# Gated context-sigmoid mixing layer followed by group-limited top-6 mixture of experts

A Trainium2 kernel in raw Bass, and a series of changes to it. Each change is traced through the code, then its result is given.

The kernel first mixes a normalised `x` with a sigmoid map built from `ctx`, then normalises again, scores the experts and picks six per token. DVE and Pool sort the chosen token–expert pairs into `TILES` tiles of 128 rows, one expert per tile, with token numbers in `slots_dram`. The shared experts, two for these inputs (`SH` = 2), run first over `UNITS` steps; then a ring of four slots handles the routed tiles: Pool gathers rows into `xg`, PE transposes and multiplies, ACT and DVE evacuate PSUM, and Pool scatter-adds `y` into `sums_dram`. SP finally loads the sums, DVE adds them to `xs`, and SP stores the result. Every engine runs its own stream, and counted semaphores such as `s_xT`, `s_wt`, `s_yc`, `s_gath` and `s_add` order the streams.

## The inputs

The reference program's inputs, by name, type and shape:

~~~text
x: float32 [4, 256, 256]
ctx_512: float32 [4, 256, 64]
g_xattn: float32 [1]
g_ffn: float32 [1]
L0_xattn_W: float32 [1, 128]
L0_xattn_b: float32 [1]
L0_ffn_w_router: float32 [256, 32]
L0_ffn_corr_bias: float32 [32]
L0_ffn_gate_w: float32 [32, 256, 176]
L0_ffn_up_w: float32 [32, 256, 176]
L0_ffn_down_w: float32 [32, 176, 256]
L0_ffn_sh_gate_w: float32 [256, 352]
L0_ffn_sh_up_w: float32 [256, 352]
L0_ffn_sh_down_w: float32 [352, 256]
~~~

## The kernel

This version passes the check below.

~~~python
from contextlib import ExitStack
import concourse.bass as bass
from concourse import mybir
F32 = mybir.dt.float32
BF16 = mybir.dt.bfloat16
I32 = mybir.dt.int32
ALU = mybir.AluOpType
ACT = mybir.ActivationFunctionType
P = 128
P_ASEM = 0.6
EPS = 1e-5
TOPK = 6
GROUPS = 8
TOPK_GROUPS = 4
RING = 4
ABSENT = -3.0e38
CHOSEN = 3.0e38
BARRED = -1.0e30
def gated_xattn_moe(nc, x, ctx, g_xattn, g_ffn, w_adj, b_adj, w_router, corr_bias, gate_w, up_w, down_w,
                    sh_gate_w, sh_up_w, sh_down_w, out):
    B, N, H = x.shape
    D = ctx.shape[2]
    E, _, M = gate_w.shape
    T = B * N
    J = T // P
    HALVES = N // P
    K = H // P
    M2 = M - P
    SH = sh_gate_w.shape[1] // M
    PER = E // GROUPS
    PAIRS = T * TOPK
    TILES = (PAIRS - E) // P + E
    TILES += -TILES % RING
    ROW = H + E
    UNITS = J * SH
    with ExitStack() as stack:
        def sb(name, shape, dt=F32):
            return stack.enter_context(nc.sbuf_tensor(name, shape, dt))
        def bank(name):
            return stack.enter_context(nc.psum_tensor(name, [P, 512], F32))
        def sem(name):
            return stack.enter_context(nc.semaphore(name))
        rows_dram = nc.dram_tensor("rows_dram", [T + P, ROW], F32, kind="Internal").ap()
        slots_dram = nc.dram_tensor("slots_dram", [P * TILES, 1], I32, kind="Internal").ap()
        sums_dram = [nc.dram_tensor(f"sum{i}_dram", [T + P, H], F32, kind="Internal").ap() for i in range(RING)]
        wgu = sb("wgu", [P, E, K, 2 * M])
        wd0 = sb("wd0", [P, E, H])
        wd1 = sb("wd1", [M2, E, H])
        sgu = sb("sgu", [P, SH, K, 2 * M])
        sd0 = sb("sd0", [P, SH, H])
        sd1 = sb("sd1", [M2, SH, H])
        xs = sb("xs", [P, J, H])
        xn = sb("xn", [P, J, H])
        xnT = sb("xnT", [P, K, T])
        ctxT = xnT[0:D, 0, :]
        ident = sb("ident", [P, P])
        before = sb("before", [P, P], BF16)
        ones = sb("ones", [P, P], BF16)
        zeros = sb("zeros", [P, ROW])
        pad_ids = sb("pad_ids", [P, TILES], I32)
        tok_ids = sb("tok_ids", [P, J], I32)
        part_i = sb("part_i", [P, 1], I32)
        part_f = sb("part_f", [P, 1])
        wij = sb("wij", [D, 2])
        wj_wide = sb("wj_wide", [D, P])
        badj = sb("badj", [P, 1])
        gates = sb("gates", [P, 2])
        tg = sb("tg", [P, 2])
        kx = sb("kx", [P, 2])
        cb = sb("cb", [P, E])
        wr = sb("wr", [P, K, E])
        stats = sb("stats", [P, J, 6])
        mv = sb("mv", [P, J, 2])
        rstd = sb("rstd", [P, J])
        power = sb("power", [P, J])
        xa = sb("xa", [P, J])
        xc = sb("xc", [P, J])
        sib = sb("sib", [P, J])
        scores = sb("scores", [P, J, E])
        gkey = sb("gkey", [P, J, GROUPS + 8 - TOPK_GROUPS])
        gmark = sb("gmark", [P, J, GROUPS + 8 - TOPK_GROUPS])
        best = sb("best", [P, J, 8])
        key = sb("key", [P, J, E + 8 - TOPK])
        mark = sb("mark", [P, J, E + 8 - TOPK])
        chosen = sb("chosen", [P, J, E])
        chosen_b = sb("chosen_b", [P, J, E], BF16)
        comb = sb("comb", [P, J, E])
        cnt_i = sb("cnt_i", [P, 2, E], I32)
        ntile = sb("ntile", [P, E])
        tend = sb("tend", [P, E])
        tbase = sb("tbase", [P, E])
        zero_e = sb("zero_e", [P, E])
        slot_i = sb("slot_i", [P, J, 8], I32)
        past = sb("past", [P, E])
        tile_e = sb("tile_e", [P, 1])
        experts = sb("experts", [1, P], I32)
        slot_ids = sb("slot_ids", [P, TILES], I32)
        idx = sb("idx", [P, 2 * RING], I32)
        wt = sb("wt", [P, RING])
        sg = sb("sg", [P, 2, M])
        h = sb("h", [P, 2, M])
        hT = sb("hT", [P, 2, 2, P])
        y = sb("y", [P, RING, H])
        xn_flat = xn[:, :, :].rearrange("p j c -> p (j c)")
        xg = xn_flat[:, 0:RING * ROW].rearrange("p (s c) -> p s c", s=RING)
        xT = xn_flat[:, RING * ROW:RING * ROW + 2 * H].rearrange("p (s k t) -> p s k t", s=2, k=K)
        wide = [xnT[:, :, :].rearrange("p k t -> p (k t)")] + [
            wgu[:, a:a + 3, :, :].rearrange("p e k m -> p (e k m)")[:, 0:J * H] for a in (0, 3)]
        sums = [xn[:, :, :]] + [w.rearrange("p (j c) -> p j c", c=H) for w in wide]
        ctx_sb = y[:, 0:2, :].rearrange("p a (b d) -> p (a b) d", d=D)
        sig, mix = y[:, 0:2, :], y[:, 2:4, :]
        sfc = y[:, 0, :].rearrange("p (j e) -> p j e", e=E)
        pos_i, pos_t, pos_q = (y[:, i, :].bitcast(I32).rearrange("p (j e) -> p j e", e=E) for i in (1, 2, 3))
        pair = chosen[:, :, :].rearrange("p j e -> p (j e)").rearrange("p (a b) -> p a b", a=4)
        pX = [bank(f"pX{i}") for i in range(2)]
        pG = [bank(f"pG{i}") for i in range(2)]
        pH = [bank(f"pH{i}") for i in range(2)]
        pY = [bank(f"pY{i}") for i in range(2)]
        xn_banks = [pX[0], pX[1], pY[0], pY[1]]
        pos_bank, count_bank, expert_bank = pH[0], pG[0], pG[1]
        s_x, s_ctx, s_small, s_wr = sem("s_x"), sem("s_ctx"), sem("s_small"), sem("s_wr")
        s_shw, s_expw = sem("s_shw"), sem("s_expw")
        s_const, s_clear = sem("s_const"), sem("s_clear")
        s_dve = sem("s_dve")
        s_pool = sem("s_pool")
        s_tanh, s_ctxT, s_ctxTc, s_wide, s_sj, s_sib = (sem(n) for n in
            ("s_tanh", "s_ctxT", "s_ctxTc", "s_wide", "s_sj", "s_sib"))
        s_var, s_rstd, s_sig, s_x1 = sem("s_var"), sem("s_rstd"), sem("s_sig"), sem("s_x1")
        s_xn, s_xnT, s_xnTc, s_logit, s_score = (sem(n) for n in ("s_xn", "s_xnT", "s_xnTc", "s_logit", "s_score"))
        s_chosen, s_comb, s_pos, s_slot, s_tile_e, s_eT, s_experts = (sem(n) for n in
            ("s_chosen", "s_comb", "s_pos", "s_slot", "s_tile_e", "s_eT", "s_experts"))
        s_rows, s_pads, s_scat, s_ids = sem("s_rows"), sem("s_pads"), sem("s_scat"), sem("s_ids")
        s_gu, s_silu, s_h, s_hT, s_hTc, s_y, s_yc = (sem(n) for n in
            ("s_gu", "s_silu", "s_h", "s_hT", "s_hTc", "s_y", "s_yc"))
        s_xT, s_xTc, s_wt, s_idx = sem("s_xT"), sem("s_xTc"), sem("s_wt"), sem("s_idx")
        s_go = sem("s_go")
        s_gath = [sem(f"s_gath{i}") for i in range(RING)]
        s_add = [sem(f"s_add{i}") for i in range(RING)]
        s_sums = [sem(f"s_sums{b}") for b in range(B)]
        s_fin, s_out = sem("s_fin"), sem("s_out")
        x_rows = x.rearrange("b (h p) c -> p (b h) c", p=P)
        out_rows = out.rearrange("b (h p) c -> p (b h) c", p=P)
        block = stack.enter_context(nc.Block())
        @block.sync
        def _(sp):
            sp.dma_start(ctx_sb, ctx.rearrange("b (h p) d -> p (b h) d", p=P)).then_inc(s_ctx, 16)
            for b in range(B):
                sp.dma_start(xs[:, b * HALVES:(b + 1) * HALVES, :],
                             x_rows[:, b * HALVES:(b + 1) * HALVES, :]).then_inc(s_x, 16)
            sp.dma_start(wr[:, :, :], w_router.rearrange("(k p) e -> p k e", p=P)).then_inc(s_wr, 16)
            for s in range(SH):
                cols = slice(s * M, (s + 1) * M)
                sp.dma_start(sgu[:, s, :, 0:M], sh_gate_w[:, cols].rearrange("(k p) m -> p k m", p=P)).then_inc(s_shw, 16)
                sp.dma_start(sgu[:, s, :, M:2 * M], sh_up_w[:, cols].rearrange("(k p) m -> p k m", p=P)).then_inc(s_shw, 16)
                sp.dma_start(sd0[:, s, :], sh_down_w[s * M:s * M + P, :]).then_inc(s_shw, 16)
                sp.dma_start(sd1[:, s, :], sh_down_w[s * M + P:(s + 1) * M, :]).then_inc(s_shw, 16)
            for e in range(E):
                sp.dma_start(wgu[:, e, :, 0:M], gate_w[e].rearrange("(k p) m -> p k m", p=P)).then_inc(s_expw, 16)
                sp.dma_start(wgu[:, e, :, M:2 * M], up_w[e].rearrange("(k p) m -> p k m", p=P)).then_inc(s_expw, 16)
            for e in range(0, E, 8):
                sp.dma_start(wd0[:, e:e + 8, :], down_w[e:e + 8, 0:P, :].rearrange("e p c -> p e c")).then_inc(s_expw, 16)
                sp.dma_start(wd1[:, e:e + 8, :], down_w[e:e + 8, P:M, :].rearrange("e p c -> p e c")).then_inc(s_expw, 16)
            for s in range(RING):
                sp.wait_ge(s_add[s], 16 * (TILES // RING))
            for b in range(B):
                js = slice(b * HALVES, (b + 1) * HALVES)
                for i, into in enumerate(sums):
                    sp.dma_start(into[:, js, :], sums_dram[i][0:T, :].rearrange("(j p) c -> p j c", p=P)[:, js, :]).then_inc(s_sums[b], 16)
            for b in range(B):
                sp.wait_ge(s_fin, b + 1)
                sp.dma_start(out_rows[:, b * HALVES:(b + 1) * HALVES, :],
                             xs[:, b * HALVES:(b + 1) * HALVES, :]).then_inc(s_out, 16)
            sp.wait_ge(s_out, 16 * B)
        @block.gpsimd
        def _(pool):
            made = [0]
            def chain(ins):
                made[0] += 1
                ins.then_inc(s_pool, 1)
                pool.wait_ge(s_pool, made[0])
            chain(pool.memset(ident[:, :], 0.0))
            pool.affine_select(out=ident[:, :], in_=ident[:, :], compare_op=ALU.not_equal, fill=1.0,
                               base=0, pattern=[[-1, P]], channel_multiplier=1).then_inc(s_const, 1)
            pool.memset(power[:, :], -0.5)
            pool.memset(ones[:, :], 1.0).then_inc(s_const, 1)
            chain(pool.memset(before[:, :], 0.0))
            chain(pool.affine_select(out=before[:, :], in_=before[:, :], compare_op=ALU.is_ge, fill=1.0,
                                     base=0, pattern=[[-1, P]], channel_multiplier=1))
            pool.iota(part_i[:, :], pattern=[[0, 1]], base=0, channel_multiplier=1).then_inc(s_const, 1)
            pool.iota(tok_ids[:, :], pattern=[[P, J]], base=0, channel_multiplier=1)
            chain(pool.iota(pad_ids[:, :], pattern=[[0, TILES]], base=T, channel_multiplier=1))
            pool.dma_start(slots_dram.rearrange("(p t) o -> p (t o)", p=P), pad_ids[:, :]).then_inc(s_pads, 16)
            chain(pool.memset(zeros[:, :], 0.0))
            pool.dma_start(rows_dram[T:T + P, :], zeros[:, :]).then_inc(s_clear, 16)
            for s in range(RING):
                pool.dma_start(sums_dram[s].rearrange("(j p) c -> p j c", p=P),
                               zeros[:, 0:H].unsqueeze(1).to_broadcast([P, J + 1, H])).then_inc(s_clear, 16)
            for n in range(2):
                pool.wait_ge(s_var, n + 1)
                pool.tensor_tensor(out=rstd[:, :], in0=rstd[:, :], in1=power[:, :], op=ALU.pow).then_inc(s_rstd, 1)
            pool.wait_ge(s_pads, 16)
            pool.wait_ge(s_slot, 1)
            for j in range(J):
                for k in range(TOPK):
                    pool.indirect_dma_start(slots_dram[:, :], bass.IndirectOffsetOnAxis(ap=slot_i[:, j, k:k + 1], axis=0),
                                            tok_ids[:, j:j + 1], None).then_inc(s_scat, 16)
            pool.wait_ge(s_scat, 16 * J * TOPK)
            pool.dma_start(slot_ids[:, :], slots_dram.rearrange("(p t) o -> p (t o)", p=P)).then_inc(s_ids, 16)
            pool.wait_ge(s_rows, 16 * (B + 1))
            pool.wait_ge(s_clear, 16 * (1 + RING))
            pool.wait_ge(s_ids, 16)
            for s in range(RING):
                chain(pool.tensor_copy(idx[:, s:s + 1], slot_ids[:, s:s + 1]))
                pool.indirect_dma_start(xg[:, s, :], None, rows_dram[:, :],
                                        bass.IndirectOffsetOnAxis(ap=idx[:, s:s + 1], axis=0)).then_inc(s_gath[s], 16)
            def turn(i, s, more, first=False):
                t = i * RING + s
                if not first:
                    pool.wait_ge(s_add[s], 16 * i)
                pool.tensor_copy(idx[:, RING + s:RING + s + 1], slot_ids[:, bass.ds(t, 1)]).then_inc(s_idx, 1)
                if more:
                    pool.wait_ge(s_xT, t + 1)
                    pool.wait_ge(s_wt, t + 1)
                    pool.tensor_copy(idx[:, s:s + 1], slot_ids[:, bass.ds(t + RING, 1)]).then_inc(s_idx, 1)
                    pool.wait_ge(s_idx, 2 * t + 2)
                    pool.sem_inc(s_go, 1)
                    pool.indirect_dma_start(xg[:, s, :], None, rows_dram[:, :],
                                            bass.IndirectOffsetOnAxis(ap=idx[:, s:s + 1], axis=0)).then_inc(s_gath[s], 16)
                else:
                    pool.wait_ge(s_idx, 2 * (TILES - RING) + s + 1)
                pool.wait_ge(s_yc, t + (J + 1))
                pool.sem_inc(s_go, 1)
                pool.indirect_dma_start(sums_dram[s][:, :],
                                        bass.IndirectOffsetOnAxis(ap=idx[:, RING + s:RING + s + 1], axis=0),
                                        y[:, s, :], None, compute_op=ALU.add).then_inc(s_add[s], 16)
            for s in range(RING):
                turn(0, s, True, first=True)
            with pool.Fori(1, TILES // RING - 1) as i:
                for s in range(RING):
                    turn(i, s, True)
            for s in range(RING):
                turn(TILES // RING - 1, s, False)
        @block.scalar
        def _(act):
            for c in range(2):
                act.dma_start(wij[:, c:c + 1], w_adj[:, c * D:(c + 1) * D].rearrange("o d -> d o")).then_inc(s_small, 16)
            act.dma_start(gates[:, 0:1], g_xattn.partition_broadcast(P)).then_inc(s_small, 16)
            act.dma_start(gates[:, 1:2], g_ffn.partition_broadcast(P)).then_inc(s_small, 16)
            act.dma_start(badj[:, :], b_adj.partition_broadcast(P)).then_inc(s_small, 16)
            act.dma_start(cb[:, :], corr_bias.partition_broadcast(P)).then_inc(s_small, 16)
            act.wait_ge(s_small, 96)
            nc.scalar.activation(tg[:, :], gates[:, :], ACT.Tanh).then_inc(s_tanh, 1)
            for c in range(2):
                act.wait_ge(s_ctxT, c + 1)
                nc.scalar.activation(ctxT[:, c * 512:(c + 1) * 512], pX[c][0:D, :], ACT.Copy).then_inc(s_ctxTc, 1)
            act.wait_ge(s_sib, 1)
            for j in range(J):
                b = j // HALVES
                if j == 0:
                    act.wait_ge(s_sj, B + 1)
                if j >= 2:
                    act.wait_ge(s_x1, j - 1)
                nc.scalar.activation(sig[:, j % 2, :], pG[b // 2][:, (b % 2) * N:(b % 2 + 1) * N], ACT.Sigmoid,
                                     bias=sib[:, j:j + 1]).then_inc(s_sig, 1)
            for j in range(0, J):
                if j % HALVES == HALVES - 1:
                    b = j // HALVES
                    act.wait_ge(s_xn, j + 1)
                    act.dma_start(rows_dram[0:T, 0:H].rearrange("(j p) c -> p j c", p=P)[:, b * HALVES:(b + 1) * HALVES, :],
                                  xn[:, b * HALVES:(b + 1) * HALVES, :]).then_inc(s_rows, 16)
                act.wait_ge(s_xnT, j + 1)
                nc.scalar.activation(xnT[:, :, j * P:(j + 1) * P],
                                     xn_banks[j % 4][:, 0:K * P].rearrange("p (k t) -> p k t", k=K),
                                     ACT.Copy).then_inc(s_xnTc, 1)
            act.wait_ge(s_logit, 1)
            nc.scalar.activation(scores[:, :, :].rearrange("p j e -> p (j e)"), pH[1][:, 0:J * E],
                                 ACT.Sigmoid).then_inc(s_score, 1)
            act.wait_ge(s_comb, 1)
            act.dma_start(rows_dram[0:T, H:ROW].rearrange("(j p) c -> p j c", p=P), comb[:, :, :]).then_inc(s_rows, 16)
            def silu(n, par):
                act.wait_ge(s_gu, n + 1)
                nc.scalar.activation(sg[:, par, :], pG[par][:, 0:M], ACT.Silu).then_inc(s_silu, 1)
            for n in range(UNITS):
                silu(n, n % 2)
            def copy_xT(t, par):
                act.wait_ge(s_xT, t + 1)
                nc.scalar.activation(xT[:, par, :, :].rearrange("p k t -> p (k t)"), pX[par][:, 0:K * P],
                                     ACT.Copy).then_inc(s_xTc, 1)
            def scale_y(t, s, reused, i):
                act.wait_ge(s_y, t + (J + 1))
                act.wait_ge(s_wt, t + 1)
                if reused:
                    act.wait_ge(s_add[s], i * 16)
                nc.scalar.activation(y[:, s, :], pY[s % 2][:, 0:H], ACT.Copy, scale=wt[:, s:s + 1]).then_inc(s_yc, 1)
            copy_xT(0, 0)
            silu(UNITS, 0)
            copy_xT(1, 1)
            def turn(i, s, left, reused=True):
                t = i * RING + s
                if left > 1:
                    silu(t + (UNITS + 1), (s + 1) % 2)
                if left > 2:
                    copy_xT(t + 2, s % 2)
                scale_y(t, s, reused, i)
            for s in range(RING):
                turn(0, s, TILES, reused=False)
            with act.Fori(1, TILES // RING - 1) as i:
                for s in range(RING):
                    turn(i, s, TILES)
            for s in range(RING):
                turn(TILES // RING - 1, s, RING - s)
        @block.tensor
        def _(pe):
            pe.wait_ge(s_const, 1)
            pe.wait_ge(s_ctx, 16)
            for j in range(J):
                ins = nc.tensor.transpose(pX[j // 4][0:D, (j % 4) * P:(j % 4 + 1) * P], ctx_sb[:, j, :], ident[:, :])
                if j % 4 == 3:
                    ins.then_inc(s_ctxT, 1)
            pe.wait_ge(s_small, 96)
            pe.wait_ge(s_wide, 1)
            pe.wait_ge(s_ctxTc, 2)
            for j in range(J):
                ins = nc.tensor.matmul(pH[0][:, j:j + 1], ctxT[:, j * P:(j + 1) * P], wij[:, 0:1], start=True, stop=True)
            ins.then_inc(s_sj, 1)
            for b in range(B):
                nc.tensor.matmul(pG[b // 2][:, (b % 2) * N:(b % 2 + 1) * N], wj_wide[:, :],
                                 ctxT[:, b * N:(b + 1) * N], start=True, stop=True).then_inc(s_sj, 1)
            for j in range(J):
                pe.wait_ge(s_xn, j + 1)
                if j >= 4:
                    pe.wait_ge(s_xnTc, j - 3)
                for k in range(K):
                    ins = nc.tensor.transpose(xn_banks[j % 4][:, k * P:(k + 1) * P], xn[:, j, k * P:(k + 1) * P], ident[:, :])
                ins.then_inc(s_xnT, 1)
            pe.wait_ge(s_wr, 16)
            for j in range(J):
                pe.wait_ge(s_xnTc, j + 1)
                for k in range(K):
                    ins = nc.tensor.matmul(pH[1][:, j * E:(j + 1) * E], xnT[:, k, j * P:(j + 1) * P], wr[:, k, :],
                                           start=(k == 0), stop=(k == K - 1))
            ins.then_inc(s_logit, 1)
            pe.wait_ge(s_chosen, 1)
            pe.wait_ge(s_const, 3)
            flat = chosen_b[:, :, :].rearrange("p j e -> p (j e)")
            nc.tensor.matmul(pos_bank[:, 0:J * E], before[:, :], flat, start=True, stop=False)
            for d in range(1, J):
                nc.tensor.matmul(pos_bank[:, d * E:J * E], ones[:, :], flat[:, 0:(J - d) * E], start=False, stop=(d == J - 1))
            for j in range(J):
                ins = nc.tensor.matmul(count_bank[:, 0:E], ones[:, :], chosen_b[:, j, :], start=(j == 0), stop=(j == J - 1))
            ins.then_inc(s_pos, 1)
            pe.wait_ge(s_tile_e, 1)
            nc.tensor.transpose(expert_bank[0:1, 0:P], tile_e[:, :], ident[:, :]).then_inc(s_eT, 1)
            pe.wait_ge(s_experts, 1)
            def gate_up(n, par, left, w):
                for k in range(K):
                    ins = nc.tensor.matmul(pG[par][:, 0:2 * M], left(k), w(k), start=(k == 0), stop=(k == K - 1))
                ins.then_inc(s_gu, 1)
            def turn_h(n, par):
                pe.wait_ge(s_h, n + 1)
                nc.tensor.transpose(pH[par][:, 0:P], h[:, par, 0:P], ident[:, :])
                nc.tensor.transpose(pH[par][0:M2, P:2 * P], h[:, par, P:M], ident[:, :]).then_inc(s_hT, 1)
            def down(n, par, bank, w0, w1, start, stop):
                pe.wait_ge(s_hTc, n + 1)
                nc.tensor.matmul(bank[:, 0:H], hT[:, par, 0, :], w0, start=start, stop=False)
                ins = nc.tensor.matmul(bank[:, 0:H], hT[0:M2, par, 1, :], w1, start=False, stop=stop)
                if stop:
                    ins.then_inc(s_y, 1)
            pe.wait_ge(s_shw, 16 * 4 * SH)
            def shared_gate_up(n):
                gate_up(n, n % 2, lambda k: xnT[:, k, (n // SH) * P:(n // SH + 1) * P], lambda k: sgu[:, n % SH, k, :])
            shared_gate_up(0)
            for n in range(UNITS):
                if n + 1 < UNITS:
                    shared_gate_up(n + 1)
                turn_h(n, n % 2)
                j, part = n // SH, n % SH
                if part == 0 and j >= 2:
                    pe.wait_ge(s_yc, j - 1)
                down(n, n % 2, pY[j % 2], sd0[:, part, :], sd1[:, part, :], part == 0, part == SH - 1)
            def transpose_x(s, rounds, par):
                pe.wait_ge(s_gath[s], 16 * rounds)
                for k in range(K):
                    ins = nc.tensor.transpose(pX[par][:, k * P:(k + 1) * P], xg[:, s, k * P:(k + 1) * P], ident[:, :])
                ins.then_inc(s_xT, 1)
            def routed_gate_up(t, par, e):
                pe.wait_ge(s_xTc, t + 1)
                gate_up(None, par, lambda k: xT[:, par, k, :], lambda k: wgu[:, bass.ds(e, 1), k, :])
            pe.wait_ge(s_expw, 16 * (2 * E + 2 * (E // 8)))
            def look_up(t):
                return pe.value_load(experts[0:1, bass.ds(t, 1)], min_val=0, max_val=E - 1)
            transpose_x(0, 1, 0)
            e_now = look_up(0)
            routed_gate_up(0, 0, e_now)
            transpose_x(1, 1, 1)
            def turn(i, s, left):
                t = i * RING + s
                e = look_up(t)
                turn_h(t + UNITS, s % 2)
                if left > 1:
                    routed_gate_up(t + 1, (s + 1) % 2, look_up(t + 1))
                if left > 2:
                    transpose_x((s + 2) % RING, i + (1 if s + 2 < RING else 2), s % 2)
                pe.wait_ge(s_yc, t + (J - 1))
                down(t + UNITS, s % 2, pY[s % 2], wd0[:, bass.ds(e, 1), :], wd1[:, bass.ds(e, 1), :], True, True)
            with pe.Fori(0, TILES // RING - 1) as i:
                for s in range(RING):
                    turn(i, s, TILES)
            for s in range(RING):
                turn(TILES // RING - 1, s, RING - s)
        @block.vector
        def _(dve):
            made = [0]
            V = nc.vector
            def link(ins):
                made[0] += 1
                ins.then_inc(s_dve, 1)
                dve.wait_ge(s_dve, made[0])
            dve.wait_ge(s_small, 96)
            V.tensor_copy(wj_wide[:, :], wij[:, 1:2].to_broadcast([D, P])).then_inc(s_wide, 1)
            V.memset(gkey[:, :, :], ABSENT)
            V.memset(key[:, :, :], ABSENT)
            V.memset(zero_e[:, :], 0.0)
            dve.wait_ge(s_tanh, 1)
            V.tensor_scalar(kx[:, 0:1], tg[:, 0:1], 1.0 - P_ASEM, None, ALU.mult)
            link(V.tensor_scalar(kx[:, 1:2], tg[:, 0:1], P_ASEM, None, ALU.mult))
            def norm_stats(n):
                for j in range(J):
                    if n == 0 and j % HALVES == 0:
                        dve.wait_ge(s_x, 16 * B)
                    link(V.bn_stats(stats[:, j, :], xs[:, j, :]))
                for j in range(J):
                    ins = V.bn_aggr(mv[:, j, :], stats[:, j, :])
                link(ins)
                V.tensor_scalar(rstd[:, :], mv[:, :, 1], EPS, None, ALU.add).then_inc(s_var, 1)
                dve.wait_ge(s_rstd, n + 1)
            norm_stats(0)
            link(V.tensor_scalar(xa[:, :], rstd[:, :], kx[:, 0:1], None, ALU.mult))
            link(V.scalar_tensor_tensor(xc[:, :], mv[:, :, 0], -1.0, xa[:, :], op0=ALU.mult, op1=ALU.mult))
            link(V.tensor_scalar(xa[:, :], xa[:, :], 1.0, None, ALU.add))
            dve.wait_ge(s_sj, 1)
            V.tensor_scalar(sib[:, :], pH[0][:, 0:J], badj[:, 0:1], None, ALU.add).then_inc(s_sib, 1)
            for j in range(J):
                link(V.tensor_scalar(mix[:, j % 2, :], xs[:, j, :], xa[:, j:j + 1], xc[:, j:j + 1], ALU.mult, ALU.add))
                dve.wait_ge(s_sig, j + 1)
                V.scalar_tensor_tensor(xs[:, j, :], sig[:, j % 2, :], kx[:, 1:2], mix[:, j % 2, :],
                                       op0=ALU.mult, op1=ALU.add).then_inc(s_x1, 1)
            dve.wait_ge(s_x1, J)
            norm_stats(1)
            for j in range(J):
                V.tensor_scalar(xn[:, j, :], xs[:, j, :], mv[:, j, 0:1], rstd[:, j:j + 1],
                                ALU.subtract, ALU.mult).then_inc(s_xn, 1)
            dve.wait_ge(s_score, 1)
            link(V.tensor_tensor(sfc[:, :, :], scores[:, :, :],
                                 cb[:, :].unsqueeze(1).to_broadcast([P, J, E]), ALU.add))
            four = sfc[:, :, :].rearrange("p j (g e) -> p (j g) e", e=PER)
            V.tensor_tensor(pair[:, 0, :], four[:, :, 0], four[:, :, 1], ALU.max)
            V.tensor_tensor(pair[:, 1, :], four[:, :, 0], four[:, :, 1], ALU.min)
            V.tensor_tensor(pair[:, 2, :], four[:, :, 2], four[:, :, 3], ALU.max)
            link(V.tensor_tensor(pair[:, 3, :], four[:, :, 2], four[:, :, 3], ALU.min))
            link(V.tensor_tensor(pair[:, 1, :], pair[:, 1, :], pair[:, 3, :], ALU.max))
            link(V.tensor_tensor(pair[:, 3, :], pair[:, 0, :], pair[:, 2, :], ALU.min))
            V.tensor_tensor(pair[:, 0, :], pair[:, 0, :], pair[:, 2, :], ALU.max)
            link(V.tensor_tensor(pair[:, 1, :], pair[:, 1, :], pair[:, 3, :], ALU.max))
            link(V.tensor_tensor(gkey[:, :, 0:GROUPS], pair[:, 0, :].rearrange("p (j g) -> p j g", g=GROUPS),
                                 pair[:, 1, :].rearrange("p (j g) -> p j g", g=GROUPS), ALU.add))
            def choose(marks, keys, n, top):
                for j in range(J):
                    ins = V.max(best[:, j, :], keys[:, j, 0:n])
                link(ins)
                link(V.memset(best[:, :, top:8], ABSENT))
                for j in range(J):
                    ins = V.match_replace(out=marks[:, j, :], in_to_replace=best[:, j, :], in_values=keys[:, j, :],
                                          imm_value=CHOSEN)
                link(ins)
            choose(gmark, gkey, GROUPS, TOPK_GROUPS)
            link(V.tensor_scalar(gmark[:, :, 0:GROUPS], gmark[:, :, 0:GROUPS], CHOSEN, BARRED, ALU.is_lt, ALU.mult))
            for e in range(PER):
                ins = V.tensor_tensor(key[:, :, 0:E].rearrange("p j (g e) -> p j g e", e=PER)[:, :, :, e],
                                      sfc[:, :, :].rearrange("p j (g e) -> p j g e", e=PER)[:, :, :, e],
                                      gmark[:, :, 0:GROUPS], ALU.add)
            link(ins)
            choose(mark, key, E, TOPK)
            V.tensor_scalar(chosen_b[:, :, :], mark[:, :, 0:E], CHOSEN, None, ALU.is_equal).then_inc(s_chosen, 1)
            link(V.tensor_scalar(chosen[:, :, :], mark[:, :, 0:E], CHOSEN, None, ALU.is_equal))
            V.scalar_tensor_tensor(comb[:, :, :], scores[:, :, :], tg[:, 1:2], chosen[:, :, :],
                                   op0=ALU.mult, op1=ALU.mult).then_inc(s_comb, 1)
            dve.wait_ge(s_pos, 1)
            link(V.tensor_scalar(cnt_i[:, 0, :], count_bank[:, 0:E], float(P - 1), None, ALU.add))
            link(V.tensor_scalar(cnt_i[:, 1, :], cnt_i[:, 0, :], 7, None, ALU.logical_shift_right))
            link(V.tensor_scalar(ntile[:, :], cnt_i[:, 1, :], 1.0, None, ALU.max))
            link(V.tensor_tensor_scan(tend[:, :], ntile[:, :], zero_e[:, :], 0.0, ALU.add, ALU.add))
            link(V.tensor_tensor(tbase[:, :], tend[:, :], ntile[:, :], ALU.subtract))
            link(V.tensor_copy(pos_i[:, :, :].rearrange("p j e -> p (j e)"), pos_bank[:, 0:J * E]))
            V.tensor_scalar(pos_t[:, :, :], pos_i[:, :, :], 7, None, ALU.logical_shift_right)
            link(V.tensor_scalar(pos_q[:, :, :], pos_i[:, :, :], P - 1, None, ALU.bitwise_and))
            link(V.scalar_tensor_tensor(mark[:, :, 0:E], pos_q[:, :, :], float(TILES), pos_t[:, :, :],
                                        op0=ALU.mult, op1=ALU.add))
            link(V.tensor_tensor(mark[:, :, 0:E], mark[:, :, 0:E], tbase[:, :].unsqueeze(1).to_broadcast([P, J, E]), ALU.add))
            link(V.scalar_tensor_tensor(mark[:, :, 0:E], mark[:, :, 0:E], 1.0, chosen[:, :, :], op0=ALU.add, op1=ALU.mult))
            for j in range(J):
                ins = V.max(best[:, j, :], mark[:, j, 0:E])
            link(ins)
            V.tensor_scalar(slot_i[:, :, :], best[:, :, :], -1.0, None, ALU.add).then_inc(s_slot, 1)
            dve.wait_ge(s_const, 3)
            link(V.tensor_copy(part_f[:, :], part_i[:, :]))
            link(V.tensor_scalar(past[:, :], tend[:, :], part_f[:, 0:1], None, ALU.is_le))
            link(V.reduce_sum(tile_e[:, :], past[:, :], axis=mybir.AxisListType.X))
            V.tensor_scalar(tile_e[:, :], tile_e[:, :], float(E - 1), None, ALU.min).then_inc(s_tile_e, 1)
            dve.wait_ge(s_eT, 1)
            V.tensor_copy(experts[0:1, :], expert_bank[0:1, 0:P]).then_inc(s_experts, 1)
            dve.wait_ge(s_experts, 1)
            def gate(n, par):
                dve.wait_ge(s_silu, n + 1)
                V.tensor_tensor(h[:, par, :], sg[:, par, :], pG[par][:, M:2 * M], ALU.mult).then_inc(s_h, 1)
            def copy_hT(n, par):
                dve.wait_ge(s_hT, n + 1)
                V.tensor_copy(hT[:, par, 0, :], pH[par][:, 0:P])
                V.tensor_copy(hT[0:M2, par, 1, :], pH[par][0:M2, P:2 * P]).then_inc(s_hTc, 1)
            gate(0, 0)
            for n in range(UNITS):
                if n + 1 < UNITS:
                    gate(n + 1, (n + 1) % 2)
                if n >= 2:
                    dve.wait_ge(s_y, n // SH - 1 if n % SH == 0 else (n - 1) // SH)
                copy_hT(n, n % 2)
                if n % SH == SH - 1:
                    j = n // SH
                    dve.wait_ge(s_y, j + 1)
                    V.scalar_tensor_tensor(xs[:, j, :], pY[j % 2][:, 0:H], tg[:, 1:2], xs[:, j, :],
                                           op0=ALU.mult, op1=ALU.add).then_inc(s_yc, 1)
            def copy_weight(t, s, rounds):
                e = dve.value_load(experts[0:1, bass.ds(t, 1)], min_val=0, max_val=E - 1)
                dve.wait_ge(s_gath[s], 16 * rounds)
                V.tensor_copy(wt[:, s:s + 1], xg[:, s, bass.ds(e + H, 1)]).then_inc(s_wt, 1)
            copy_weight(0, 0, 1)
            gate(UNITS, 0)
            copy_weight(1, 1, 1)
            def turn(i, s, left, first=False):
                t = i * RING + s
                if not first or s >= 2:
                    dve.wait_ge(s_y, t + (J - 1))
                copy_hT(t + UNITS, s % 2)
                if left > 1:
                    gate(t + (UNITS + 1), (s + 1) % 2)
                if left > 2:
                    if not first or s >= 2:
                        dve.wait_ge(s_yc, t + (J - 1))
                    copy_weight(t + 2, (s + 2) % RING, i + (1 if s + 2 < RING else 2))
            for s in range(RING):
                turn(0, s, TILES, first=True)
            with dve.Fori(1, TILES // RING - 1) as i:
                for s in range(RING):
                    turn(i, s, TILES)
            for s in range(RING):
                turn(TILES // RING - 1, s, RING - s)
            for b in range(B):
                js = slice(b * HALVES, (b + 1) * HALVES)
                dve.wait_ge(s_sums[b], 16 * RING)
                V.tensor_tensor(sums[0][:, js, :], sums[0][:, js, :], sums[1][:, js, :], ALU.add)
                link(V.tensor_tensor(sums[2][:, js, :], sums[2][:, js, :], sums[3][:, js, :], ALU.add))
                link(V.tensor_tensor(xs[:, js, :], xs[:, js, :], sums[0][:, js, :], ALU.add))
                V.tensor_tensor(xs[:, js, :], xs[:, js, :], sums[2][:, js, :], ALU.add).then_inc(s_fin, 1)
_INS = ['x', 'ctx_512', 'g_xattn', 'g_ffn', 'L0_xattn_W', 'L0_xattn_b', 'L0_ffn_w_router', 'L0_ffn_corr_bias',
        'L0_ffn_gate_w', 'L0_ffn_up_w', 'L0_ffn_down_w', 'L0_ffn_sh_gate_w', 'L0_ffn_sh_up_w', 'L0_ffn_sh_down_w']
_OUTS = [((4, 256, 256), 'float32')]
def kernel(**inputs):
    import numpy as _np
    import concourse.bacc as _bacc
    from concourse import mybir as _mybir
    from concourse.bass_utils import run_bass_kernel_spmd as _run
    nc = _bacc.Bacc("TRN2", target_bir_lowering=False, num_devices=1)
    arrays, args = {}, []
    for name in _INS:
        a = _np.ascontiguousarray(inputs[name])
        arrays[f"in_{name}_dram"] = a
        args.append(nc.dram_tensor(f"in_{name}_dram", a.shape, _mybir.dt.from_np(a.dtype), kind="ExternalInput").ap())
    for i, (shape, dtype) in enumerate(_OUTS):
        dt = _mybir.dt.from_np(_np.dtype(dtype))
        args.append(nc.dram_tensor(f"out_{i}_dram", shape, dt, kind="ExternalOutput").ap())
    gated_xattn_moe(nc, *args)
    r = _run(nc, [arrays], core_ids=[0])
    got = tuple(r.results[0][f"out_{i}_dram"] for i in range(len(_OUTS)))
    return got[0]
~~~

## The check

Each version is built for the chip and then run in the instruction-level simulator with its race detector on. The run must end, and the outputs must be finite and agree with the reference within bounds. A version can fail by a data race (a PSUM bank conflict among them), a semaphore race, a deadlock, NaN or inf, wrong values, a read of memory that it has not written, or a refusal by the build. The simulator fills memory that was never written with NaN and refuses most reads of bytes that still belong to an earlier tile.

## Change 1, to the kernel above

~~~diff
--- before.py
+++ after.py
@@ -229,8 +229,12 @@
                 else:
                     pool.wait_ge(s_idx, 2 * (TILES - RING) + s + 1)
                 pool.wait_ge(s_yc, t + (J + 1))
+                if s >= 2:
+                    pool.wait_ge(s_add[s - 2], i * 16 + 16)
+                elif not first:
+                    pool.wait_ge(s_add[s + 2], i * 16)
                 pool.sem_inc(s_go, 1)
-                pool.indirect_dma_start(sums_dram[s][:, :],
+                pool.indirect_dma_start(sums_dram[s % 2][:, :],
                                         bass.IndirectOffsetOnAxis(ap=idx[:, RING + s:RING + s + 1], axis=0),
                                         y[:, s, :], None, compute_op=ALU.add).then_inc(s_add[s], 16)
             for s in range(RING):
~~~

The scatter-add in `turn` now targets `sums_dram[s % 2]`, with new waits on `s_add[s - 2]` or `s_add[s + 2]`, while the final sum still reads four buffers. Two things are to be checked: whether each add into a shared buffer starts only after the previous add into it has landed, and whether `sums_dram[2]` and `sums_dram[3]` hold zeros when they are read.

Buffer 0 now takes the adds of slots 0 and 2, buffer 1 those of slots 1 and 3, and Pool issues slots 0 to 3 in each round `i`. Each add raises its own `s_add` by 16. For `s >= 2`, `pool.wait_ge(s_add[s - 2], i * 16 + 16)` asks for `i + 1` landed adds of the partner, including this round's. For `s < 2` in later rounds, `pool.wait_ge(s_add[s + 2], i * 16)` asks for all the partner's earlier rounds. In round 0, slots 0 and 1 have no predecessor.

So two accumulates never overlap in one buffer, which the DMA page of the Trainium skill requires because a write landing inside an accumulate is lost. Every awaited add was already issued by Pool, so these waits close no circle.

The clearing loop still runs over `range(RING)`, and Pool waits for `16 * (1 + RING)` = 80, all five clears, before its first gather. No add names buffers 2 and 3 any more. SP loads them after all four `s_add` waits and reads zeros.

Verdict: it passes the check.

Result: the version passed the check.

## Change 2, on top of change 1

~~~diff
--- before.py
+++ after.py
@@ -42,7 +42,7 @@
             return stack.enter_context(nc.semaphore(name))
         rows_dram = nc.dram_tensor("rows_dram", [T + P, ROW], F32, kind="Internal").ap()
         slots_dram = nc.dram_tensor("slots_dram", [P * TILES, 1], I32, kind="Internal").ap()
-        sums_dram = [nc.dram_tensor(f"sum{i}_dram", [T + P, H], F32, kind="Internal").ap() for i in range(RING)]
+        sums_dram = [nc.dram_tensor(f"sum{i}_dram", [T + P, H], F32, kind="Internal").ap() for i in range(2)]
         wgu = sb("wgu", [P, E, K, 2 * M])
         wd0 = sb("wd0", [P, E, H])
         wd1 = sb("wd1", [M2, E, H])
@@ -104,9 +104,6 @@
         xn_flat = xn[:, :, :].rearrange("p j c -> p (j c)")
         xg = xn_flat[:, 0:RING * ROW].rearrange("p (s c) -> p s c", s=RING)
         xT = xn_flat[:, RING * ROW:RING * ROW + 2 * H].rearrange("p (s k t) -> p s k t", s=2, k=K)
-        wide = [xnT[:, :, :].rearrange("p k t -> p (k t)")] + [
-            wgu[:, a:a + 3, :, :].rearrange("p e k m -> p (e k m)")[:, 0:J * H] for a in (0, 3)]
-        sums = [xn[:, :, :]] + [w.rearrange("p (j c) -> p j c", c=H) for w in wide]
         ctx_sb = y[:, 0:2, :].rearrange("p a (b d) -> p (a b) d", d=D)
         sig, mix = y[:, 0:2, :], y[:, 2:4, :]
         sfc = y[:, 0, :].rearrange("p (j e) -> p j e", e=E)
@@ -136,8 +133,7 @@
         s_go = sem("s_go")
         s_gath = [sem(f"s_gath{i}") for i in range(RING)]
         s_add = [sem(f"s_add{i}") for i in range(RING)]
-        s_sums = [sem(f"s_sums{b}") for b in range(B)]
-        s_fin, s_out = sem("s_fin"), sem("s_out")
+        s_sums, s_fin, s_out = sem("s_sums"), sem("s_fin"), sem("s_out")
         x_rows = x.rearrange("b (h p) c -> p (b h) c", p=P)
         out_rows = out.rearrange("b (h p) c -> p (b h) c", p=P)
         block = stack.enter_context(nc.Block())
@@ -162,10 +158,8 @@
                 sp.dma_start(wd1[:, e:e + 8, :], down_w[e:e + 8, P:M, :].rearrange("e p c -> p e c")).then_inc(s_expw, 16)
             for s in range(RING):
                 sp.wait_ge(s_add[s], 16 * (TILES // RING))
-            for b in range(B):
-                js = slice(b * HALVES, (b + 1) * HALVES)
-                for i, into in enumerate(sums):
-                    sp.dma_start(into[:, js, :], sums_dram[i][0:T, :].rearrange("(j p) c -> p j c", p=P)[:, js, :]).then_inc(s_sums[b], 16)
+            for i, into in enumerate((xn[:, :, :], xnT[:, :, :].rearrange("p k t -> p (k t)").rearrange("p (j c) -> p j c", c=H))):
+                sp.dma_start(into, sums_dram[i][0:T, :].rearrange("(j p) c -> p j c", p=P)).then_inc(s_sums, 16)
             for b in range(B):
                 sp.wait_ge(s_fin, b + 1)
                 sp.dma_start(out_rows[:, b * HALVES:(b + 1) * HALVES, :],
@@ -192,9 +186,9 @@
             pool.dma_start(slots_dram.rearrange("(p t) o -> p (t o)", p=P), pad_ids[:, :]).then_inc(s_pads, 16)
             chain(pool.memset(zeros[:, :], 0.0))
             pool.dma_start(rows_dram[T:T + P, :], zeros[:, :]).then_inc(s_clear, 16)
-            for s in range(RING):
-                pool.dma_start(sums_dram[s].rearrange("(j p) c -> p j c", p=P),
-                               zeros[:, 0:H].unsqueeze(1).to_broadcast([P, J + 1, H])).then_inc(s_clear, 16)
+            for s in range(2):
+                for j in range(J + 1):
+                    pool.dma_start(sums_dram[s][j * P:(j + 1) * P, :], zeros[:, 0:H]).then_inc(s_clear, 16)
             for n in range(2):
                 pool.wait_ge(s_var, n + 1)
                 pool.tensor_tensor(out=rstd[:, :], in0=rstd[:, :], in1=power[:, :], op=ALU.pow).then_inc(s_rstd, 1)
@@ -207,7 +201,7 @@
             pool.wait_ge(s_scat, 16 * J * TOPK)
             pool.dma_start(slot_ids[:, :], slots_dram.rearrange("(p t) o -> p (t o)", p=P)).then_inc(s_ids, 16)
             pool.wait_ge(s_rows, 16 * (B + 1))
-            pool.wait_ge(s_clear, 16 * (1 + RING))
+            pool.wait_ge(s_clear, 16 * (1 + 2 * (J + 1)))
             pool.wait_ge(s_ids, 16)
             for s in range(RING):
                 chain(pool.tensor_copy(idx[:, s:s + 1], slot_ids[:, s:s + 1]))
@@ -228,7 +222,7 @@
                                             bass.IndirectOffsetOnAxis(ap=idx[:, s:s + 1], axis=0)).then_inc(s_gath[s], 16)
                 else:
                     pool.wait_ge(s_idx, 2 * (TILES - RING) + s + 1)
-                pool.wait_ge(s_yc, t + (J + 1))
+                pool.wait_ge(s_yc, t + (UNITS + 1))
                 if s >= 2:
                     pool.wait_ge(s_add[s - 2], i * 16 + 16)
                 elif not first:
@@ -260,8 +254,8 @@
             act.wait_ge(s_sib, 1)
             for j in range(J):
                 b = j // HALVES
-                if j == 0:
-                    act.wait_ge(s_sj, B + 1)
+                if j % HALVES == 0:
+                    act.wait_ge(s_sj, b + 2)
                 if j >= 2:
                     act.wait_ge(s_x1, j - 1)
                 nc.scalar.activation(sig[:, j % 2, :], pG[b // 2][:, (b % 2) * N:(b % 2 + 1) * N], ACT.Sigmoid,
@@ -558,13 +552,13 @@
                     turn(i, s, TILES)
             for s in range(RING):
                 turn(TILES // RING - 1, s, RING - s)
+            dve.wait_ge(s_sums, 32)
+            dve.wait_ge(s_yc, J + TILES)
+            second = xnT[:, :, :].rearrange("p k t -> p (k t)").rearrange("p (j c) -> p j c", c=H)
             for b in range(B):
                 js = slice(b * HALVES, (b + 1) * HALVES)
-                dve.wait_ge(s_sums[b], 16 * RING)
-                V.tensor_tensor(sums[0][:, js, :], sums[0][:, js, :], sums[1][:, js, :], ALU.add)
-                link(V.tensor_tensor(sums[2][:, js, :], sums[2][:, js, :], sums[3][:, js, :], ALU.add))
-                link(V.tensor_tensor(xs[:, js, :], xs[:, js, :], sums[0][:, js, :], ALU.add))
-                V.tensor_tensor(xs[:, js, :], xs[:, js, :], sums[2][:, js, :], ALU.add).then_inc(s_fin, 1)
+                link(V.tensor_tensor(xn[:, js, :], xn[:, js, :], second[:, js, :], ALU.add))
+                V.tensor_tensor(xs[:, js, :], xs[:, js, :], xn[:, js, :], ALU.add).then_inc(s_fin, 1)
 _INS = ['x', 'ctx_512', 'g_xattn', 'g_ffn', 'L0_xattn_W', 'L0_xattn_b', 'L0_ffn_w_router', 'L0_ffn_corr_bias',
         'L0_ffn_gate_w', 'L0_ffn_up_w', 'L0_ffn_down_w', 'L0_ffn_sh_gate_w', 'L0_ffn_sh_up_w', 'L0_ffn_sh_down_w']
 _OUTS = [((4, 256, 256), 'float32')]
~~~

The change keeps two `sums_dram` buffers, clears them in blocks, reloads them into `xn` and `xnT`, and alters the waits on `s_yc` and `s_sj`. Two things are to be checked: whether `s_yc` can reach `t + (UNITS + 1)` before the add it gates is needed, and whether `sig` can be computed from `pG` once `s_sj` reaches `b + 2`, given the remaining matmuls.

DVE raises `s_yc` J = 8 times in the shared loop, and ACT raises it once per routed tile. With two shared experts `UNITS` is 16, so the add at `t` = 0 asks for 17, which is nine routed tiles. The fifth tile's `scale_y` waits for `s_add[0]` at 16, which only that add supplies, so this threshold is out of reach. Pool gets there only after `s_slot`, whose routing data depends on the sigmoids, so the next place is met first.

On PE the `pH[0]` matmuls raise `s_sj` to 1, the matmul of `b` = 0 to 2 and that of `b` = 1 to 3. With N = 256 both of the latter write `pG[0]`, in columns 0:256 and 256:512 of one 2 KiB bank, on all 128 partitions.

At `j` = 0, `act.wait_ge(s_sj, b + 2)` passes at 2, and ACT reads `pG[0]` while nothing orders it after PE's write for `b` = 1. The PSUM page of the Trainium skill makes such a pair a collision even at disjoint columns when the two accesses happen at the same time, so a chip can be harmed too.

Verdict: it fails with a data race.

Result: the version failed with a data race.

~~~text
PsumBankConflict: PSUM bank conflict (core 0): Activation READ(pG0) and the earlier PE WRITE(pG0) both use PSUM bank 2, partitions 0-31, and nothing orders them: the earlier instruction is PE instruction #18 and engine Activation is only synchronized with PE instructions through #17. Two engines may not access one 2048-byte PSUM bank within the same 32-partition quadrant at the same time, reads included and whether or not their bytes overlap (here partitions 0-127 on PE and 0-127 on Activation): the bank is one single-ported RAM per partition and the hardware does not arbitrate. On trn2 the NEFF runs to completion and NRT reports TRAINIUM_NC_ERROR_TYPE_PSUM_COLLISION (NRT_EXEC_COMPLETED_WITH_ERR, code 1004), a colliding read can return corrupted data and a colliding Activation or DVE write is mostly dropped; measured for every pairing of a PE write, an Activation read or write and a DVE read or write in one block, clean across quadrants and across banks. Order the two with a semaphore wait, or put them on different banks. (neuron-cc's scheduler fences such pairs, in a pass concourse does not run; Tile serializes the accesses to each PSUM bank.)
[cut]
~~~

## Change 3, on top of change 1

~~~diff
--- before.py
+++ after.py
@@ -42,7 +42,7 @@
             return stack.enter_context(nc.semaphore(name))
         rows_dram = nc.dram_tensor("rows_dram", [T + P, ROW], F32, kind="Internal").ap()
         slots_dram = nc.dram_tensor("slots_dram", [P * TILES, 1], I32, kind="Internal").ap()
-        sums_dram = [nc.dram_tensor(f"sum{i}_dram", [T + P, H], F32, kind="Internal").ap() for i in range(RING)]
+        sums_dram = [nc.dram_tensor(f"sum{i}_dram", [T + P, H], F32, kind="Internal").ap() for i in range(2)]
         wgu = sb("wgu", [P, E, K, 2 * M])
         wd0 = sb("wd0", [P, E, H])
         wd1 = sb("wd1", [M2, E, H])
@@ -104,9 +104,6 @@
         xn_flat = xn[:, :, :].rearrange("p j c -> p (j c)")
         xg = xn_flat[:, 0:RING * ROW].rearrange("p (s c) -> p s c", s=RING)
         xT = xn_flat[:, RING * ROW:RING * ROW + 2 * H].rearrange("p (s k t) -> p s k t", s=2, k=K)
-        wide = [xnT[:, :, :].rearrange("p k t -> p (k t)")] + [
-            wgu[:, a:a + 3, :, :].rearrange("p e k m -> p (e k m)")[:, 0:J * H] for a in (0, 3)]
-        sums = [xn[:, :, :]] + [w.rearrange("p (j c) -> p j c", c=H) for w in wide]
         ctx_sb = y[:, 0:2, :].rearrange("p a (b d) -> p (a b) d", d=D)
         sig, mix = y[:, 0:2, :], y[:, 2:4, :]
         sfc = y[:, 0, :].rearrange("p (j e) -> p j e", e=E)
@@ -136,8 +133,7 @@
         s_go = sem("s_go")
         s_gath = [sem(f"s_gath{i}") for i in range(RING)]
         s_add = [sem(f"s_add{i}") for i in range(RING)]
-        s_sums = [sem(f"s_sums{b}") for b in range(B)]
-        s_fin, s_out = sem("s_fin"), sem("s_out")
+        s_sums, s_fin, s_out = sem("s_sums"), sem("s_fin"), sem("s_out")
         x_rows = x.rearrange("b (h p) c -> p (b h) c", p=P)
         out_rows = out.rearrange("b (h p) c -> p (b h) c", p=P)
         block = stack.enter_context(nc.Block())
@@ -162,10 +158,8 @@
                 sp.dma_start(wd1[:, e:e + 8, :], down_w[e:e + 8, P:M, :].rearrange("e p c -> p e c")).then_inc(s_expw, 16)
             for s in range(RING):
                 sp.wait_ge(s_add[s], 16 * (TILES // RING))
-            for b in range(B):
-                js = slice(b * HALVES, (b + 1) * HALVES)
-                for i, into in enumerate(sums):
-                    sp.dma_start(into[:, js, :], sums_dram[i][0:T, :].rearrange("(j p) c -> p j c", p=P)[:, js, :]).then_inc(s_sums[b], 16)
+            for i, into in enumerate((xn[:, :, :], xnT[:, :, :].rearrange("p k t -> p (k t)").rearrange("p (j c) -> p j c", c=H))):
+                sp.dma_start(into, sums_dram[i][0:T, :].rearrange("(j p) c -> p j c", p=P)).then_inc(s_sums, 16)
             for b in range(B):
                 sp.wait_ge(s_fin, b + 1)
                 sp.dma_start(out_rows[:, b * HALVES:(b + 1) * HALVES, :],
@@ -192,9 +186,9 @@
             pool.dma_start(slots_dram.rearrange("(p t) o -> p (t o)", p=P), pad_ids[:, :]).then_inc(s_pads, 16)
             chain(pool.memset(zeros[:, :], 0.0))
             pool.dma_start(rows_dram[T:T + P, :], zeros[:, :]).then_inc(s_clear, 16)
-            for s in range(RING):
-                pool.dma_start(sums_dram[s].rearrange("(j p) c -> p j c", p=P),
-                               zeros[:, 0:H].unsqueeze(1).to_broadcast([P, J + 1, H])).then_inc(s_clear, 16)
+            for s in range(2):
+                for j in range(J + 1):
+                    pool.dma_start(sums_dram[s][j * P:(j + 1) * P, :], zeros[:, 0:H]).then_inc(s_clear, 16)
             for n in range(2):
                 pool.wait_ge(s_var, n + 1)
                 pool.tensor_tensor(out=rstd[:, :], in0=rstd[:, :], in1=power[:, :], op=ALU.pow).then_inc(s_rstd, 1)
@@ -207,7 +201,7 @@
             pool.wait_ge(s_scat, 16 * J * TOPK)
             pool.dma_start(slot_ids[:, :], slots_dram.rearrange("(p t) o -> p (t o)", p=P)).then_inc(s_ids, 16)
             pool.wait_ge(s_rows, 16 * (B + 1))
-            pool.wait_ge(s_clear, 16 * (1 + RING))
+            pool.wait_ge(s_clear, 16 * (1 + 2 * (J + 1)))
             pool.wait_ge(s_ids, 16)
             for s in range(RING):
                 chain(pool.tensor_copy(idx[:, s:s + 1], slot_ids[:, s:s + 1]))
@@ -223,7 +217,6 @@
                     pool.wait_ge(s_wt, t + 1)
                     pool.tensor_copy(idx[:, s:s + 1], slot_ids[:, bass.ds(t + RING, 1)]).then_inc(s_idx, 1)
                     pool.wait_ge(s_idx, 2 * t + 2)
-                    pool.sem_inc(s_go, 1)
                     pool.indirect_dma_start(xg[:, s, :], None, rows_dram[:, :],
                                             bass.IndirectOffsetOnAxis(ap=idx[:, s:s + 1], axis=0)).then_inc(s_gath[s], 16)
                 else:
@@ -558,13 +551,13 @@
                     turn(i, s, TILES)
             for s in range(RING):
                 turn(TILES // RING - 1, s, RING - s)
+            dve.wait_ge(s_sums, 32)
+            dve.wait_ge(s_yc, J + TILES)
+            second = xnT[:, :, :].rearrange("p k t -> p (k t)").rearrange("p (j c) -> p j c", c=H)
             for b in range(B):
                 js = slice(b * HALVES, (b + 1) * HALVES)
-                dve.wait_ge(s_sums[b], 16 * RING)
-                V.tensor_tensor(sums[0][:, js, :], sums[0][:, js, :], sums[1][:, js, :], ALU.add)
-                link(V.tensor_tensor(sums[2][:, js, :], sums[2][:, js, :], sums[3][:, js, :], ALU.add))
-                link(V.tensor_tensor(xs[:, js, :], xs[:, js, :], sums[0][:, js, :], ALU.add))
-                V.tensor_tensor(xs[:, js, :], xs[:, js, :], sums[2][:, js, :], ALU.add).then_inc(s_fin, 1)
+                link(V.tensor_tensor(xn[:, js, :], xn[:, js, :], second[:, js, :], ALU.add))
+                V.tensor_tensor(xs[:, js, :], xs[:, js, :], xn[:, js, :], ALU.add).then_inc(s_fin, 1)
 _INS = ['x', 'ctx_512', 'g_xattn', 'g_ffn', 'L0_xattn_W', 'L0_xattn_b', 'L0_ffn_w_router', 'L0_ffn_corr_bias',
         'L0_ffn_gate_w', 'L0_ffn_up_w', 'L0_ffn_down_w', 'L0_ffn_sh_gate_w', 'L0_ffn_sh_up_w', 'L0_ffn_sh_down_w']
 _OUTS = [((4, 256, 256), 'float32')]
~~~

The change keeps two `sums_dram` buffers, clears them in blocks, reloads them into `xn` and `xnT`, and drops the `s_go` increment before the gather in `turn`. Two things are to be checked: whether `xn` and `xnT` have no pending readers or writers when the sums are loaded, and whether the gather still starts only after its `s_xT`, `s_wt` and `s_idx` waits are met.

`xn` holds `xg` and `xT` during the routed phase; gathers and `copy_xT` write it, PE and `copy_weight` read it. The last add waits for `s_yc` at `TILES + J`, the full total, so every `scale_y` has finished. Each `scale_y` waited for `s_y`, behind PE's transposes and matmuls, and for `s_wt`, behind DVE's read of `xg`. SP loads only after all four `s_add` counts are full. `xnT` was last read by the shared matmuls, which PE finishes before the routed ones, because matmuls complete in program order (TensorE page of the Trainium skill). Neither buffer has a pending user. The two loads raise `s_sums` to 32, as DVE awaits; the 1 + 2 × 9 = 19 clears give 304, the new threshold.

`s_go` is only incremented; no line waits on it. Ahead of the gather Pool still waits for `s_xT` and `s_wt` at `t + 1`, so `xg[:, s, :]` has been read. The turn's two index copies bring `s_idx` to `2 * t + 2`, and that wait still precedes the gather.

Verdict: it passes the check.

Result: the version passed the check.

## Change 4, on top of change 3

~~~diff
--- before.py
+++ after.py
@@ -217,16 +217,17 @@
                     pool.wait_ge(s_wt, t + 1)
                     pool.tensor_copy(idx[:, s:s + 1], slot_ids[:, bass.ds(t + RING, 1)]).then_inc(s_idx, 1)
                     pool.wait_ge(s_idx, 2 * t + 2)
+                    pool.sem_inc(s_go, 1)
                     pool.indirect_dma_start(xg[:, s, :], None, rows_dram[:, :],
                                             bass.IndirectOffsetOnAxis(ap=idx[:, s:s + 1], axis=0)).then_inc(s_gath[s], 16)
                 else:
                     pool.wait_ge(s_idx, 2 * (TILES - RING) + s + 1)
-                pool.wait_ge(s_yc, t + (J + 1))
+                pool.wait_ge(s_yc, t + (UNITS + 1))
                 if s >= 2:
                     pool.wait_ge(s_add[s - 2], i * 16 + 16)
                 elif not first:
                     pool.wait_ge(s_add[s + 2], i * 16)
-                pool.sem_inc(s_go, 1)
+                pool.wait_ge(s_ids, 16)
                 pool.indirect_dma_start(sums_dram[s % 2][:, :],
                                         bass.IndirectOffsetOnAxis(ap=idx[:, RING + s:RING + s + 1], axis=0),
                                         y[:, s, :], None, compute_op=ALU.add).then_inc(s_add[s], 16)
~~~

The change restores the `s_go` increment before the gather, waits for `s_yc` at `t + (UNITS + 1)`, and puts a wait on `s_ids` where the add's `s_go` increment stood. Two things are to be checked: whether the add starts only after its `s_yc` and `s_add` waits are met, and whether `s_yc` can reach the new threshold before any later step needs that add.

Ahead of the add stand Pool's waits on `s_yc` and on the partner's `s_add`, and then `pool.wait_ge(s_ids, 16)`. One DMA raised `s_ids` to 16, and Pool already waited for it before the first gathers, so this wait passes at once. No line waits on `s_go`. The add's order therefore holds.

`s_yc` gets J = 8 increments from DVE and one per `scale_y` from ACT. With two shared experts `UNITS` is 16, so Pool's turn 0 asks for 17, or nine scaled tiles. Before that wait Pool has gathered tiles 0 to 3 and tile 4; tile 5 belongs to turn 1, behind the wait.

ACT scales tiles 0, 1 and 2, which makes 11. In turn 3 it runs `copy_xT(t + 2, s % 2)` before `scale_y`, and needs `s_xT` at 6. PE has transposed five tiles and waits in `transpose_x` for `s_gath[1]` at 32, which stands at 16. The missing 16 come from Pool's turn 1. Pool waits for ACT, ACT for PE, and PE for Pool.

Verdict: it deadlocks.

Result: the version deadlocked.

~~~text
DeadlockException: Deadlock detected!
simulate(): machine quiescent with 10 timeline(s) still parked — deadlock:
  Core 0: PL waits for ACT, ACT waits for PE, PE waits for PL.
  The program has branches, so an instruction said to be still to come may never run.
  Core 0: PL is stuck at I-379 (EventSemaphore, just before kernel.py:231): s_yc (Sem142) is 11 and must be >= 17. ACT I-733 (Activation, kernel.py:292) would add 1, but comes 2 instructions after I-730, where ACT is stuck; 8 more instructions would add to it.
  Core 0: ACT is stuck at I-730 (Activation, kernel.py:285): s_xT (Sem143) is 5 and must be >= 6. PE I-1161 (Matmult, kernel.py:382) adds 1 on each pass of its loop, and PE is stuck in that loop at I-1347; 5 more instructions would add to it.
[cut]
~~~

## Change 5, on top of change 3

~~~diff
--- before.py
+++ after.py
@@ -130,7 +130,6 @@
         s_gu, s_silu, s_h, s_hT, s_hTc, s_y, s_yc = (sem(n) for n in
             ("s_gu", "s_silu", "s_h", "s_hT", "s_hTc", "s_y", "s_yc"))
         s_xT, s_xTc, s_wt, s_idx = sem("s_xT"), sem("s_xTc"), sem("s_wt"), sem("s_idx")
-        s_go = sem("s_go")
         s_gath = [sem(f"s_gath{i}") for i in range(RING)]
         s_add = [sem(f"s_add{i}") for i in range(RING)]
         s_sums, s_fin, s_out = sem("s_sums"), sem("s_fin"), sem("s_out")
@@ -221,12 +220,11 @@
                                             bass.IndirectOffsetOnAxis(ap=idx[:, s:s + 1], axis=0)).then_inc(s_gath[s], 16)
                 else:
                     pool.wait_ge(s_idx, 2 * (TILES - RING) + s + 1)
-                pool.wait_ge(s_yc, t + (J + 1))
+                pool.wait_ge(s_yc, t + (UNITS + 1))
                 if s >= 2:
                     pool.wait_ge(s_add[s - 2], i * 16 + 16)
                 elif not first:
                     pool.wait_ge(s_add[s + 2], i * 16)
-                pool.sem_inc(s_go, 1)
                 pool.indirect_dma_start(sums_dram[s % 2][:, :],
                                         bass.IndirectOffsetOnAxis(ap=idx[:, RING + s:RING + s + 1], axis=0),
                                         y[:, s, :], None, compute_op=ALU.add).then_inc(s_add[s], 16)
~~~

The change removes the semaphore `s_go` with its remaining increment before the scatter-add, and waits for `s_yc` at `t + (UNITS + 1)` instead of `t + (J + 1)`. Two things are to be checked: whether the gather and the add in `turn` still start only after the waits printed before them, and whether `s_yc` can reach the new threshold before any later step needs that add.

The version it starts from uses `s_go` in one line, an increment ahead of the add, and no line waits on it. Declaration and increment go together, so no name is left dangling. The gather still follows Pool's waits on `s_xT`, `s_wt` and `s_idx`; the add still follows those on `s_yc` and the partner's `s_add`. Both orders hold.

For `s_yc`, DVE supplies J = 8 in the shared loop and ACT one per routed `scale_y`. Two shared experts make `UNITS` 16, so the add of turn 0 needs 17, that is nine scaled tiles. Pool has by then issued the gathers of tiles 0 to 4. Tile 5 would be gathered in turn 1.

PE, in its turn 3, waits in `transpose_x` for `s_gath[1]` at 32, with 16 present, so `s_xT` stays at 5. ACT's turn 3 needs `s_xT` at 6 in `copy_xT` and never gets to `scale_y` of tile 3. `s_yc` stops at 8 + 3 = 11. Pool waits for ACT, ACT for PE, and PE for a gather behind Pool's own wait.

Verdict: it deadlocks.

Result: the version deadlocked.

~~~text
DeadlockException: Deadlock detected!
simulate(): machine quiescent with 10 timeline(s) still parked — deadlock:
  Core 0: PL waits for ACT, ACT waits for PE, PE waits for PL.
  The program has branches, so an instruction said to be still to come may never run.
  Core 0: PL is stuck at I-379 (RegisterMove, just before kernel.py:228): s_yc (Sem142) is 11 and must be >= 17. ACT I-713 (Activation, kernel.py:289) would add 1, but comes 2 instructions after I-710, where ACT is stuck; 8 more instructions would add to it.
  Core 0: ACT is stuck at I-710 (Activation, kernel.py:282): s_xT (Sem143) is 5 and must be >= 6. PE I-1141 (Matmult, kernel.py:379) adds 1 on each pass of its loop, and PE is stuck in that loop at I-1327; 5 more instructions would add to it.
[cut]
~~~
